# A change to a kernel

A Trainium2 kernel in raw Bass. Each change is traced through the code before it is run; then its result is given, and at the end why.

## The inputs

The reference program's inputs, by name, type and shape:

~~~text
x: float32 [3125, 256]
src: int32 [50000]
dst: int32 [50000]
edge_type_6: int32 [50000]
edge_type_64: int32 [50000]
node_type_3: int32 [3125]
L0_gnn_query_emb: float32 [256]
L0_gnn_Wq: float32 [256, 256]
L0_gnn_bq: float32 [256]
L0_gnn_Wk: float32 [256, 256]
L0_gnn_bk: float32 [256]
L0_gnn_Wv: float32 [256, 256]
L0_gnn_bv: float32 [256]
L0_gnn_rel_w: float32 [64, 64]
L0_gnn_Wo: float32 [256, 256]
L0_gnn_bo: float32 [256]
L0_gnn_gamma: float32 [256]
L0_gnn_beta: float32 [256]
L1_gnn_Wk: float32 [3, 256, 256]
L1_gnn_bk: float32 [3, 256]
L1_gnn_Wq: float32 [3, 256, 256]
L1_gnn_bq: float32 [3, 256]
L1_gnn_Wv: float32 [3, 256, 256]
L1_gnn_bv: float32 [3, 256]
L1_gnn_Wa: float32 [3, 256, 256]
L1_gnn_ba: float32 [3, 256]
L1_gnn_rel_pri: float32 [6, 4]
L1_gnn_rel_att: float32 [6, 4, 64, 64]
L1_gnn_rel_msg: float32 [6, 4, 64, 64]
L1_gnn_skip: float32 [3]
L1_gnn_ln_g: float32 [3, 256]
L1_gnn_ln_b: float32 [3, 256]
~~~

## The kernel

This version passes the check below. Parts that the changes do not touch are left out, as marked.

~~~python
import concourse.bass as bass
from concourse import mybir
from contextlib import ExitStack
FP = mybir.dt.float32
BF = mybir.dt.bfloat16
I32 = mybir.dt.int32
ALU = mybir.AluOpType
ACT = mybir.ActivationFunctionType
AX = mybir.AxisListType
N = 3125
E = 50000
D = 256
H = 4
DK = D // H
NR = 6
NREL = 64
NTY = 3
TROWS = 3 * NTY
P = 125
NT = N // P
ROWS = (slice(0, 112), slice(112, P))
EW = 256
NROW = -(-E // EW)
STEPS = NROW + NT - 1
# ... lines 25 to 37 left out
G = 11
NB = STEPS // G
KROWS = H * G
KVRING = 2 * G
KVW = 2 * D + 8
SUMW = D + 1
FLW = EW + 2
ENDS = 2 * STEPS
EP = 110
EC = ENDS // EP
# ... lines 48 to 55 left out
class Tally:
    def __init__(self, eng, sem):
        self.eng, self.sem, self.n, self.at = eng, sem, 0, 0
    def done(self, ins):
        self.n += 1
        ins.then_inc(self.sem, 1)
        self.eng.wait_ge(self.sem, self.at + self.n)
    def turn(self, i, each):
        self.at, self.n = i * each, 0
def sbuf(ctx, nc, name, shape, dt):
    return ctx.enter_context(nc.sbuf_tensor(name, shape, dt))
def semaphores(ctx, nc, prefix):
    made = []
    def sem(name):
        made.append(nc.alloc_semaphore(prefix + name))
        return made[-1]
    def give_back():
        nc.clear_and_free_semaphores(made)
        nc.all_engine_barrier()
    ctx.callback(give_back)
    return sem
class Persistent:
    def __init__(self, ctx, nc):
        self.ident = sbuf(ctx, nc, "ident_wide", [128, 132], FP)
        self.part = sbuf(ctx, nc, "part", [128, 1], FP)
        self.iota = sbuf(ctx, nc, "iota", [128, PE_ROWS], FP)
        self.ones = sbuf(ctx, nc, "ones", [128, 128], FP)
        self.eps = sbuf(ctx, nc, "eps", [128, 1], FP)
        self.words_q = sbuf(ctx, nc, "words_q", [1, NB], I32)
        self.words_acc = sbuf(ctx, nc, "words_acc", [1, NB], I32)
        self.rowi = sbuf(ctx, nc, "rowi", [Q, 2], I32)
        self.idx = sbuf(ctx, nc, "idx", [128, STEPS, 2], I32)
        self.ecol = sbuf(ctx, nc, "ecol", [128, STEPS, 2], FP)
        self.ncol = sbuf(ctx, nc, "ncol", [128, STEPS, 2], FP)
        self.fcol = sbuf(ctx, nc, "fcol", [128, STEPS, 2], FP)
        self.to_cols = sbuf(ctx, nc, "to_cols", [WP, WC], I32)
        self.word_cols = sbuf(ctx, nc, "word_cols", [WP, WC], I32)
        self.Qs = sbuf(ctx, nc, "Qs", [128, NT, 3, D], BF)
        self.acc_ends = sbuf(ctx, nc, "acc", [128, NT, ACCW], FP)
        self.acc = self.acc_ends[0:P, :, :]
        dram = lambda name, shape, dt: nc.dram_tensor(name, shape, dt, kind="Internal").ap()
        self.edges = dram("edges", [NROW, 4, EW], I32)
        self.meta = dram("meta", [2, STEPS, 2 * EW], BF)
        self.flags = [dram(f"flags{n}", [STEPS, 2, FLW], BF) for n in range(2)]
        self.keys = [dram(f"keys{n}", [1 + ENDS], FP) for n in range(2)]
        self.step_keys = dram("step_keys", [2, Q, 2 * EW], FP)
        self.sums = dram("sums", [STEPS, 2, SUMW], FP)
        self.stat = dram("stat", [2, NB, KROWS, 2], FP)
        self.xd, self.hd, self.x1d, self.h1d = [dram(name, [P, NT, D], FP) for name in ("xd", "hd", "x1d", "h1d")]
        self.type_rowd, self.type_hotd = dram("type_rowd", [1, N], BF), dram("type_hotd", [TROWS, N], BF)
        self.laterd = dram("laterd", [TROWS, 2], FP)
        self.kv0 = dram("kv0", [N + STEPS, 2 * D], FP)
        self.kv1 = dram("kv1", [N * NR, 2 * D], FP)
        self.joint = dram("joint", [N + ENDS, SUMW], FP)
        self.to_flat = dram("to_flat", [NROW * EW], I32)
        self.word_flat = dram("word_flat", [NROW * EW], I32)
# ... lines 112 to 117 stand in the diff
                out=self.words.rearrange("r (e o) -> (r e) o", o=1),
                out_offset=bass.IndirectOffsetOnAxis(ap=self.to_cols[:, c:c + 1], axis=0),
                in_=self.word_cols[:, c:c + 1], in_offset=None).then_inc(self.words_sent, 16)
            self.words_begun = c + 1
# ... lines 122 to 128 left out
def flat(ap):
    return ap.rearrange("p a b -> p (a b)")
# ... lines 131 to 143 left out
def order_phase(nc, g, src, dst, et6, et64):
    with ExitStack() as ctx:
        sb = lambda name, shape, dt: sbuf(ctx, nc, "r_" + name, shape, dt)
        sem = semaphores(ctx, nc, "r_")
        OW = 400
        OP = E // OW
        QF = NROW // 2
        CROWS = 7
        CH, CHUNKS = CROWS * EW, NROW // CROWS
# ... lines 153 to 157 left out
        after = sb("after", [OP, OW], I32)
# ... lines 159 to 166 left out
        keys = sb("keys", [QF, CH], FP)
# ... lines 168 to 203 left out
        def _(sp):
# ... lines 205 to 222 left out
            with sp.If(sort > 0):
                sp.dma_start(fields[:, :, :, :], g.edges.rearrange("(q b) a e -> q b a e", b=2)).then_inc(fields_loaded, 16)
                def load(c, first):
                    if not first:
                        sp.wait_ge(chunk_used, c)
                    sp.dma_start(chunk[:, :, :], g.edges[bass.ds(c * CROWS, CROWS), 0, :].partition_broadcast(QF)) \
                        .then_inc(chunk_loaded, 16)
# ... lines 230 to 314 left out
def setup_phase(nc, g, x, inputs):
    with ExitStack() as ctx:
        sb = lambda name, shape, dt: sbuf(ctx, nc, name, shape, dt)
        ps = lambda name, shape: ctx.enter_context(nc.psum_tensor(name, shape, FP))
        sem = semaphores(ctx, nc, "e_")
# ... lines 320 to 365 left out
        pool_own = sem("pool_own")
# ... lines 367 to 395 left out
        def _(sp):
            sp.dma_start(lasti[0:1, 0:full], g.edges[0:full, 0, EW - 1:EW].rearrange("r a -> a r"),
                         allow_slow_non_contiguous=True).then_inc(last_loaded, 16)
# ... lines 399 to 434 left out
        def _(dve):
# ... lines 436 to 441 left out
            dve.sem_inc(last_ready, 1)
# ... lines 443 to 447 left out
            nc.vector.tensor_scalar(M[:, :], kio[:, :], start[:, 0:1], None, ALU.is_ge).then_inc(m_ready, 1)
# ... lines 449 to 476 left out
            dve.sem_inc(meta_ready, 1)
# ... lines 478 to 499 left out
            dve.sem_inc(flags_ready, 1)
            dve.sem_inc(cols_in_ready, 1)
# ... lines 502 to 505 left out
def regroup_phase(nc, g):
    with ExitStack() as ctx:
        sb = lambda name, shape, dt: sbuf(ctx, nc, "y_" + name, shape, dt)
        sem = semaphores(ctx, nc, "y_")
# ... lines 510 to 518 left out
        from_far = sb("from_far", [Q, 2, EW], FP)
        end_key = sb("end_key", [Q, 2, 2], FP)
# ... lines 521 to 532 stand in the diff
        in_ready = [sem(f"in_ready{n}") for n in range(3)]
        cols_ready = [sem(f"cols_ready{n}") for n in range(3)]
        dve_own = sem("dve_own")
        block = ctx.enter_context(nc.Block())
        @block.sync
# ... lines 538 to 553 stand in the diff
            pool.wait_ge(g.words_sent, 16 * WC)
            for b in range(2):
# ... lines 556 to 561 stand in the diff
                pe.wait_ge(in_ready[n], 1)
                for b in range(2):
                    for f in range(2):
                        ins = nc.tensor.transpose(psT[n][:, (2 * b + f) * Q:(2 * b + f + 1) * Q],
                                                  rows[:, b, f * 128:f * 128 + 128], g.eye(Q))
                ins.then_inc(cols_ready[n], 1)
# ... lines 568 to 574 stand in the diff
            dve.wait_ge(kept_loaded, 32)
            t.done(nc.vector.tensor_scalar(valid[:, :, :], key[:, :, :], 0.0, None, ALU.is_ge))
# ... lines 577 to 582 left out
            dve.sem_inc(in_ready[0], 1)
# ... lines 584 to 601 left out
            dve.sem_inc(keys_ready, 1)
# ... lines 603 to 615 left out
def project_rank_phase(nc, g, inputs, query, Wq, bq, Wk, bk, Wv, bv):
    with ExitStack() as ctx:
        sb = lambda name, shape, dt: sbuf(ctx, nc, name, shape, dt)
        sem = semaphores(ctx, nc, "")
# ... lines 620 to 655 left out
        ksem = semaphores(ctx, nc, "k_")
# ... lines 657 to 667 left out
        before = flat(g.acc_ends[:, :, :])[0:RP, 0:0 + NR * RW].rearrange("p (r e) -> p r e", e=RW)
# ... lines 669 to 672 left out
        to = dst
# ... lines 674 to 680 left out
        edges_loaded = ksem("loaded")
# ... lines 682 to 687 left out
        to_ready = ksem("to_ready")
        words_stored = ksem("stored")
# ... lines 690 to 693 left out
        HALF = 3 * D // 2
# ... lines 695 to 697 left out
        def _(sp):
# ... lines 699 to 704 left out
            sp.dma_start(prev[1:RP, :], g.edges[1:NROW - 1:2, 0, EW - 1:EW],
                         allow_slow_non_contiguous=True).then_inc(edges_loaded, 16)
            sp.dma_start(next_[0:RP - 1, :], g.edges[2:NROW:2, 0, 0:1],
                         allow_slow_non_contiguous=True).then_inc(edges_loaded, 16)
# ... lines 709 to 786 left out
        def _(dve):
# ... lines 788 to 811 left out
            def move(i, u, first):
# ... lines 813 to 817 left out
                for c in range(2):
                    cols = slice(c * HALF, (c + 1) * HALF)
# ... lines 820 to 822 left out
            def rank(part):
# ... lines 824 to 895 left out
                elif part == 32:
                    nc.vector.tensor_tensor(at[:, :], at[:, :], before[:, 0, :], ALU.add)
                    kt.done(nc.vector.tensor_tensor(behind[:, 0, :], behind[:, 0, :], behind[:, 2, :], ALU.add))
                    nc.vector.tensor_tensor(to[:, :], at[:, :], behind[:, 0, :], ALU.add).then_inc(to_ready, 1)
# ... lines 900 to 977 left out
SLOTS_ALL = STEPS + ACC + 1
HOTP = 2
DRAIN = STEPS + SCORE - WEIGH
HOTA = 3
METAR = 4
METAR1 = 6
ENDS_GROUP = (1, 5)
ENDS_SLOTS = 4
SUMS = 3
def at_slot(k, lag):
    return k - lag if 0 <= k - lag < STEPS else None
# ... lines 989 to 995 stand in the diff
        sem = semaphores(ctx, nc, L)
        rows_in = N if layer == 0 else N * NR
        MW = 2 * EW if layer == 0 else EW
        ring = METAR if layer == 0 else METAR1
        per, slots = ENDS_GROUP[layer], ENDS_SLOTS
        ENDR = per * slots
        scale = DK ** -0.5 if layer == 0 else 1.0
        kv = sb("kv", [128, KVRING, 2, KVW], FP)
        meta = sb("meta", [128, ring, 2, MW], BF)
# ... lines 1005 to 1008 left out
        inv = sb("inv", [128, 2 * KROWS], FP)
        fl = sb("fl", [KROWS, 2, 2, FLW], BF)
        fwd = sb("fwd", [KROWS, EW], FP)
        top = sb("top", [KROWS, 2, EW], FP)
        less = sb("less", [KROWS, EW], FP)
        expo = sb("expo", [KROWS, EW], FP)
        run = sb("run", [KROWS, EW], FP)
        total = sb("total", [KROWS, 2, EW], FP)
        ends = sb("ends", [128, ENDR, SUMW], FP)
        relf = sb("relf", [2 * NREL, DK], FP) if layer == 0 else None
        relp = sb("relp", [2 * NREL, 3, DK], BF) if layer == 0 else None
        rel = sb("rel", [2 * NREL, DK], BF) if layer == 0 else None
        psQ = [ctx.enter_context(nc.psum_tensor(f"{L}psQ{s}", [128, 512], FP)) for s in range(2)]
        psR = [ctx.enter_context(nc.psum_tensor(f"{L}psR{s}", [128, 512], FP)) for s in range(2 if layer == 0 else 0)]
# ... lines 1023 to 1053 left out
        ends_stored = [sem(f"ends_stored{u}") for u in range(slots)]
# ... lines 1055 to 1076 left out
        def _(sp):
            if layer == 0:
                for n in range(2):
                    sp.dma_start(relf[n * NREL:(n + 1) * NREL, :], rel_w).then_inc(rel_loaded, 16)
# ... lines 1081 to 1088 left out
            def load_flags(b):
                if b >= 2:
                    sp.wait_ge(total_ready, b - 1)
                for h in range(H):
                    sp.dma_start(fl[h * G:(h + 1) * G, b % 2, :, :], g.flags[layer][b * G:(b + 1) * G, :, :]) \
                        .then_inc(flags_loaded[b % 2], 16)
# ... lines 1095 to 1100 stand in the diff
                b, rest = divmod(k, G)
                if rest == 6 and 0 < b < NB:
# ... lines 1103 to 1114 left out
                if j is not None and j % per == per - 1:
                    u = (j // per) % slots
                    sp.wait_ge(ends_ready, j + 1)
                    sp.dma_start(g.sums[j - per + 1:j + 1].rearrange("k e w -> e k w"),
                                 ends[P:P + 2, u * per:(u + 1) * per, :]).then_inc(ends_stored[u], 16)
            for u in range(slots):
                sp.wait_ge(ends_stored[u], 16 * (STEPS // ENDR))
            for u in range(2):
                sp.wait_ge(stat_stored[u], 32 * (NB // 2))
        @block.scalar
        def _(act):
            def weigh(j, f):
                for h in range(H):
# ... lines 1128 to 1130 left out
            for k in range(SLOTS_ALL):
# ... lines 1132 to 1142 left out
                if j is not None:
                    act.wait_ge(sum_ready, j + 1)
                    if j >= ENDR and j % per == 0:
                        act.wait_ge(ends_stored[(j // per) % slots], 16 * (j // ENDR))
                    nc.scalar.copy(ends[96:PE_ROWS, j % ENDR, :], psA[j % SUMS][96:PE_ROWS, 0:SUMW]).then_inc(ends_ready, 1)
        @block.tensor
        def _(pe):
# ... lines 1150 to 1157 left out
            def relation(j):
# ... lines 1159 to 1161 left out
                for f in range(2):
                    cols = slice(EW + f * 128, EW + f * 128 + 128)
# ... lines 1164 to 1179 left out
            for k in range(SLOTS_ALL):
# ... lines 1181 to 1197 left out
                if b is not None:
                    pe.wait_ge(total_ready, b + 1)
                    for n in range(2):
                        for f in range(2):
                            cols = slice(f * 128, f * 128 + 128)
# ... lines 1203 to 1206 left out
                if j is not None:
# ... lines 1208 to 1213 left out
                    for f in range(2):
                        ins = nc.tensor.matmul(psA[j % SUMS][0:PE_ROWS, 0:SUMW], hota[:, j % HOTA, f, :],
                                               kv[:, j % KVRING, f, D:D + SUMW], start=(f == 0), stop=(f == 1))
                    ins.then_inc(sum_ready, 1)
# ... lines 1218 to 1225 stand in the diff
                t.done(nc.vector.tensor_scalar(relf[:, :], relf[:, :], 0.2, None, ALU.mult))
                for s in range(3):
                    t.done(nc.vector.tensor_copy(relp[:, s, :], relf[:, :]))
# ... lines 1229 to 1232 left out
            dve.sem_inc(start_ready, 1)
# ... lines 1234 to 1241 left out
            def one_hot(j):
# ... lines 1243 to 1245 left out
                dve.wait_ge(meta_loaded[p % ring], (32 if layer == 0 else 16) * (p // ring + 1))
                if p >= HOTP:
                    dve.wait_ge(query_ready, 2 * (p - HOTP) + 2)
                nc.vector.tensor_scalar(hot[:, p % HOTP, :, :], meta[:, p % ring, :, :], g.part[:, 0:1], None,
                                        ALU.is_equal).then_inc(hot_ready, 1)
            def add_relation(j):
                keys = by_head(key_part(j))
# ... lines 1253 to 1257 left out
            def multiply(j):
                keys = key_part(j)
# ... lines 1260 to 1270 left out
            def weigh_late(j):
                dve.wait_ge(weights_ready, j // G + 1)
                values = kv[:, j % KVRING, 1, D:2 * D].rearrange("p (h e) -> p h e", h=H)
                nc.vector.tensor_tensor(values, values, W[:, (j // G) % 2, 1, :, j % G].unsqueeze(2)
                                        .to_broadcast([128, H, DK]), ALU.mult).then_inc(weighted_late, 1)
            def hot_sum(j):
                if j >= HOTA:
                    dve.wait_ge(sum_ready, j - HOTA + 1)
                nc.vector.tensor_tensor(hota[:, j % HOTA, :, :],
                                        g.iota[:, :].unsqueeze(1).to_broadcast([128, 2, PE_ROWS]),
                                        g.ecol[:, j, :].unsqueeze(2).to_broadcast([128, 2, PE_ROWS]),
                                        ALU.is_equal).then_inc(hota_ready, 1)
            def add_up(j, base):
# ... lines 1284 to 1286 left out
                nc.vector.tensor_tensor(acc2[:, bass.ds(base, SUMW)], acc2[:, bass.ds(base, SUMW)],
                                        psA[j % SUMS][0:PE_ROWS, 0:SUMW], ALU.add).then_inc(added, 1)
            def hide(b):
                dve.wait_ge(score_ready, (b + 1) * G)
                s = S[:, b % 2, :, :, :]
                nc.vector.tensor_tensor(s, s, g.ncol[:, b * G:(b + 1) * G, :].rearrange("p k f -> p f k")
                                        .unsqueeze(2).to_broadcast([128, 2, H, G]), ALU.add).then_inc(masked, 1)
# ... lines 1294 to 1304 left out
            def subtract(b):
# ... lines 1306 to 1318 left out
            def invert(b):
                dve.wait_ge(cols_ready, b + 1)
                nc.vector.reciprocal(inv[:, :], psW[:, 2 * KROWS:4 * KROWS]).then_inc(inv_ready, 1)
# ... lines 1322 to 1336 left out
            for k in range(SLOTS_ALL):
# ... lines 1338 to 1358 left out
                in_chain(k, 1, max_back)
# ... lines 1360 to 1366 stand in the diff
        sem = semaphores(ctx, nc, L)
        scale = DK ** -0.5 if layer == 0 else 1.0
# ... lines 1369 to 1378 stand in the diff
        fwd = sb("fwd", [H, ENDS], FP)
        top = sb("top", [H, ENDS], FP)
        part = sb("part", [H, ENDS], FP)
        total = sb("total", [H, ENDS], FP)
        coef = sb("coef", [EP, EC, H], FP)
        lead = sb("lead", [EP, ENDS], FP)
        group = sb("group", [EP, EC, ENDS], FP)
        leadc = sb("leadc", [EP, EC], FP)
        inside = sb("inside", [EP, EC], FP)
        dump = sb("dump", [EP, EC], FP)
        to = sb("to", [EP, EC], FP)
        toi = sb("toi", [EP, EC], I32)
# ... lines 1391 to 1397 stand in the diff
        diff_ready = sem("diff_ready")
# ... lines 1399 to 1401 left out
        group_ready = sem("group_ready")
        scaled = sem("scaled")
        merged = sem("merged")
# ... lines 1405 to 1420 stand in the diff
            sp.dma_start(rows[:, :, :], g.sums.rearrange("k e w -> (k e) w").rearrange("(c p) w -> p c w", p=EP)) \
                .then_inc(rows_loaded, 16)
            load_ahead(sp)
        @block.gpsimd
        def _(pool):
# ... lines 1426 to 1432 stand in the diff
                nc.gpsimd.indirect_dma_start(
                    out=table.rearrange("n (a d) -> (n a) d", a=2) if layer == 0 else table[:, :],
                    out_offset=bass.IndirectOffsetOnAxis(ap=toi[:, c:c + 1], axis=0),
                    in_=final[:, c, :], in_offset=None).then_inc(scattered, 16)
            pool.wait_ge(scattered, 16 * EC)
        @block.scalar
        def _(act):
            act.wait_ge(diff_ready, 1)
            nc.scalar.activation(part[:, :], fwd[:, :], ACT.Exp, scale=scale).then_inc(part_ready, 1)
            for c in range(EC):
                act.wait_ge(merged, c + 1)
                nc.scalar.copy(final[:, c, :], psT[c][0:EP, 0:MW]).then_inc(final_ready, 1)
        @block.tensor
        def _(pe):
# ... lines 1447 to 1452 left out
            pe.wait_ge(group_ready, 1)
            pe.wait_ge(scaled, 1)
            for c in range(EC):
                for n in range(EC):
                    ins = nc.tensor.matmul(psT[c][0:EP, 0:MW], group[:, n, c * EP:(c + 1) * EP], rows[:, n, 0:MW],
                                           start=(n == 0), stop=(n == EC - 1))
                ins.then_inc(merged, 1)
# ... lines 1460 to 1488 stand in the diff
            t.done(nc.vector.tensor_tensor(fwd[:, :], stat[:, 0, :], top[:, :], ALU.subtract))
            dve.sem_inc(diff_ready, 1)
            t.done(nc.vector.tensor_tensor(count[:, :], count[:, :], stat[:, 1, :], ALU.mult))
            dve.wait_ge(part_ready, 1)
            t.done(nc.vector.tensor_tensor(part[:, :], part[:, :], count[:, :], ALU.mult))
            t.done(nc.vector.tensor_tensor_scan(fwd[:, :], link[:, 0:ENDS], part[:, :], 0.0, ALU.mult, ALU.add))
            t.done(nc.vector.tensor_tensor_scan(total[:, ::-1], link[:, ENDS:0:-1], fwd[:, ::-1], 0.0, ALU.mult, ALU.max))
            dve.sem_inc(total_ready, 1)
            dve.wait_ge(cols_ready, 1)
            c2 = coef[:, :, :].rearrange("p c h -> p (c h)")
            t.done(nc.vector.reciprocal(c2, psC[0:EP, EC * H:2 * EC * H]))
            t.done(nc.vector.tensor_tensor(c2, c2, psC[0:EP, 0:EC * H], ALU.mult))
            dve.wait_ge(rows_loaded, 16)
            if layer == 1:
                nc.vector.tensor_tensor(rows[:, :, D:SUMW].rearrange("p c a -> p (c a)"), linkc[:, 0, :], linkc[:, 1, :],
                                        ALU.not_equal)
            for c in range(EC):
                x = rows[:, c, 0:D].rearrange("p (h e) -> p h e", h=H)
                ins = nc.vector.tensor_tensor(x, x, coef[:, c, :].unsqueeze(2).to_broadcast([EP, H, DK]), ALU.mult)
            ins.then_inc(scaled, 1)
class Types:
    def __init__(self, ctx, nc, name):
        self.hot = sbuf(ctx, nc, "type_hot" + name, [TROWS, N], BF)
        self.row = sbuf(ctx, nc, "type_row" + name, [128, N], BF)
        self.of = sbuf(ctx, nc, "type_of" + name, [TROWS, 1], FP)
        self.later = sbuf(ctx, nc, "later" + name, [TROWS, 2], FP)
# ... lines 1515 to 1518 left out
    def load_rows(self, sp, g, sem):
        sp.dma_start(self.hot[:, :], g.type_hotd).then_inc(sem, 16)
        sp.dma_start(self.later[:, :], g.laterd).then_inc(sem, 16)
        sp.dma_start(self.row[:, :], g.type_rowd[0:1, :].rearrange("a n -> (a n)").partition_broadcast(128)).then_inc(sem, 16)
def load_three_times(eng, tensor, rows, sem):
    for s in range(3):
        eng.dma_start(tensor[s * NTY:(s + 1) * NTY, :], rows).then_inc(sem, 16)
# ... lines 1526 to 1530 left out
class EarlyInputs:
    def __init__(self, ctx, nc, weights):
        sb = lambda name, shape, dt: sbuf(ctx, nc, "i_" + name, shape, dt)
        sem = semaphores(ctx, nc, "ei_")
        self.weights = weights
        self.Wo = sb("Wo", [128, 2, D], FP)
        self.bt = sb("b", [TROWS, 3 * D], FP)
        self.R = sb("R", [128, 2, H // 2, NR * DK], FP)
        self.pri = sb("pri", [128, NR, H], FP)
        self.loaded = sem("loaded")
        self.bias_loaded = sem("bias_loaded")
        self.rel_loaded = sem("rel_loaded")
# ... lines 1543 to 1547 left out
    def load_rest(self, sp):
        Wo, bq, bk, bv, _, _, rel_pri = self.weights
        sp.dma_start(self.pri[:, :, :], rel_pri.partition_broadcast(128)).then_inc(self.rel_loaded, 16)
        for n, b in enumerate((bq, bk, bv)):
            load_three_times(sp, self.bt[:, n * D:(n + 1) * D], b, self.bias_loaded)
        sp.dma_start(self.Wo[:, :, :], Wo.rearrange("(c k) n -> k c n", c=2)).then_inc(self.loaded, 16)
class NodeWindows:
    def __init__(self, ctx, nc, g):
        sb = lambda name, shape, dt: sbuf(ctx, nc, "n_" + name, shape, dt)
        sem = semaphores(ctx, nc, "nw_")
        self.x = sb("x", [P, 2 * NU, D], FP)
        self.h = sb("h", [P, 2 * NU, D], FP)
        self.v0 = sb("v0", [P, 2 * NU, D], FP)
        self.Wt = sb("W", [128, D // 128, NTY, 3 * D], FP)
        self.type_rows = g.Qs[:, :, :, :].rearrange("p t s d -> p (t s d)")[:, 0:2 * N].bitcast(I32)
        self.bo, self.gamma, self.beta = sb("bo", [P, D], FP), sb("gamma", [P, D], FP), sb("beta", [P, D], FP)
        self.rows_loaded = sem("rows_loaded")
        self.types_loaded = sem("types_loaded")
        self.w_loaded = sem("w_loaded")
        self.node_loaded = [sem(f"node_loaded{i}") for i in range(NIT)]
    def load_group(self, sp, g, i):
        at = (i % 2) * NU
        for to, rows in ((self.x, g.xd), (self.h, g.hd)):
            for r in ROWS:
                sp.dma_start(to[r, at:at + NU, :], rows[r, i * NU:(i + 1) * NU, :]).then_inc(self.node_loaded[i], 16)
    def load(self, sp, g, node_type, bo, gamma, beta, Wq, Wk, Wv):
        self.load_group(sp, g, 0)
        for to, vec in ((self.bo, bo), (self.gamma, gamma), (self.beta, beta)):
            sp.dma_start(to[:, :], row_bc(vec, P)).then_inc(self.rows_loaded, 16)
        sp.dma_start(self.type_rows, row_bc(node_type, 128)).then_inc(self.types_loaded, 16)
        self.load_group(sp, g, 1)
        for n, W in enumerate((Wq, Wk, Wv)):
            for c in range(D // 128):
                sp.dma_start(self.Wt[:, c, :, n * D:(n + 1) * D], W[:, c * 128:(c + 1) * 128, :].rearrange("t k n -> k t n")) \
                    .then_inc(self.w_loaded, 16)
class Output1Inputs:
    def __init__(self, ctx, nc):
        sb = lambda name, shape, dt: sbuf(ctx, nc, "f_" + name, shape, dt)
        sem = semaphores(ctx, nc, "fi_")
        self.Wt = sb("W", [128, D // 128, NTY, D], FP)
        self.by_type = sb("by_type", [TROWS, 3 * D + 1], FP)
        self.loaded = sem("loaded")
        self.w_loaded = sem("w_loaded")
        self.node_loaded = [sem(f"node_loaded{i}") for i in range(NIT)]
    def load(self, sp, g, ty, Wa, ba, skip, ln_g, ln_b):
        ty.load_rows(sp, g, self.loaded)
        load_three_times(sp, self.by_type[:, 3 * D:3 * D + 1], skip.rearrange("(n a) -> n a", a=1), self.loaded)
        for n, vec in enumerate((ba, ln_g, ln_b)):
            load_three_times(sp, self.by_type[:, n * D:(n + 1) * D], vec, self.loaded)
        for n in range(NTY):
            sp.dma_start(self.Wt[:, :, n, :], Wa[n].rearrange("(c k) n -> k c n", c=D // 128)).then_inc(self.w_loaded, 16)
        for i in range(NIT):
            rows = slice(i * NU, (i + 1) * NU)
            for to, at in ((g.X1, g.x1d), (g.Hn, g.h1d)):
                for r in ROWS:
                    sp.dma_start(to[r, rows, :], at[r, rows, :]).then_inc(self.node_loaded[i], 16)
def output_typed_phase(nc, g, ty, early, win):
    with ExitStack() as ctx:
        sb = lambda name, shape, dt: sbuf(ctx, nc, "t_" + name, shape, dt)
        sem = semaphores(ctx, nc, "t_")
        HALF = 3 * D // 2
# ... lines 1609 to 1632 left out
        loaded, bias_loaded, rel_loaded = early.loaded, early.bias_loaded, early.rel_loaded
# ... lines 1634 to 1670 left out
        kvT_ready = sem("kvT_ready")
# ... lines 1672 to 1678 stand in the diff
        q_free = g.Qs[0:P, :, :, :].rearrange("p t s d -> p (t s d)").bitcast(FP)
        acc_free = flat(g.acc[:, :, :])
# ... lines 1681 to 1691 left out
        def load_values(eng, first, last):
            for u in range(first, last):
                for r in ROWS:
                    eng.dma_start(V0[r, u:u + 1, :], v0t[r, u:u + 1, D:2 * D]).then_inc(v_first[u], 16)
        @block.sync
        def _(sp):
# ... lines 1698 to 1703 left out
            def store_x1(i):
                at = (i % 2) * NU
                sp.wait_ge(x1_ready, (i + 1) * NU)
                for r in ROWS:
# ... lines 1708 to 1713 stand in the diff
                k = s - LATE
# ... lines 1715 to 1728 left out
                if is_tile(k - 1):
                    sp.wait_ge(rel_by_dve, 4 * k)
                    sp.wait_ge(rel_by_act, 4 * k)
                    for r in ROWS:
                        sp.dma_start(table[r, k - 1:k, :], table_tile(k - 1)[r].rearrange("p (a n) -> p a n", a=1)) \
                            .then_inc(stored[(k - 1) % 2], 16)
            sp.wait_ge(types_saved, 48)
# ... lines 1736 to 1748 stand in the diff
            def turn_input(k):
# ... lines 1750 to 1762 left out
            def output(a):
# ... lines 1764 to 1770 left out
            def relate(k, pair):
# ... lines 1772 to 1775 left out
                for m in (2 * pair, 2 * pair + 1):
# ... lines 1777 to 1781 left out
                    nc.tensor.matmul(psR[m % 2][0:P, 0:NR * DK], kvT[rows, k % 2, col * P:(col + 1) * P],
                                     R[rows, m // H, h // 2, :], start=True, stop=True).then_inc(rel_in_psum, 1)
            def product(k):
                pe.wait_ge(hm_ready, k + 1)
                for b in range(2):
                    if k >= 1:
                        pe.wait_ge(qkv_ready, 2 * k - 1 + b)
                    cols = slice(b * HALF, (b + 1) * HALF)
# ... lines 1790 to 1809 left out
            pe.wait_ge(loaded, 16)
# ... lines 1811 to 1828 left out
        def _(dve):
# ... lines 1830 to 1844 left out
            def scale():
                dve.wait_ge(rel_loaded, 16 * (2 * H + 1))
                for h in range(H):
                    rows = slice((h % 2) * DK, (h % 2 + 1) * DK)
                    keys = R[rows, 0, h // 2, :].rearrange("d (r e) -> d r e", r=NR)
# ... lines 1850 to 2050 left out
def layer1_output_phase(nc, g, ty, inputs, out):
    with ExitStack() as ctx:
        sb = lambda name, shape, dt: sbuf(ctx, nc, "f_" + name, shape, dt)
        sem = semaphores(ctx, nc, "f_")
# ... lines 2055 to 2061 left out
        joint = sb("joint", [P, NT, SUMW], FP)
# ... lines 2063 to 2084 left out
        loaded, w_loaded, node_loaded = inputs.loaded, inputs.w_loaded, inputs.node_loaded
# ... lines 2086 to 2110 left out
        stored = [sem(f"stored{u}") for u in range(NU)]
# ... lines 2112 to 2237 left out
        def _(dve):
# ... lines 2239 to 2243 left out
            dve.sem_inc(gate_ready, 1)
# ... lines 2245 to 2264 left out
            def output(a):
# ... lines 2266 to 2277 left out
            def normalise(a):
# ... lines 2279 to 2283 left out
                nc.vector.tensor_scalar(norm[:, a % NU, :], y[:, a % NU, :], mv[:, a % NU, 0:1], rstd[:, a % NU:a % NU + 1],
                                        ALU.subtract, ALU.mult).then_inc(norm_ready, 1)
# ... lines 2286 to 2318 left out
def gnn(nc, x, src, dst, et6, et64, node_type, query, Wq0, bq0, Wk0, bk0, Wv0, bv0, rel_w, Wo, bo, gamma, beta,
        Wk1, bk1, Wq1, bq1, Wv1, bv1, Wa, ba, rel_pri, rel_att, rel_msg, skip, ln_g, ln_b, out):
    with ExitStack() as ctx:
        g = Persistent(ctx, nc)
        order_phase(nc, g, src, dst, et6, et64)
        with ExitStack() as output:
            inputs = EarlyInputs(output, nc, (Wo, bq1, bk1, bv1, rel_att, rel_msg, rel_pri))
            with ExitStack() as early:
# ... lines 2327 to 2343 stand in the diff
        'L0_gnn_beta', 'L1_gnn_Wk', 'L1_gnn_bk', 'L1_gnn_Wq', 'L1_gnn_bq', 'L1_gnn_Wv', 'L1_gnn_bv', 'L1_gnn_Wa',
        'L1_gnn_ba', 'L1_gnn_rel_pri', 'L1_gnn_rel_att', 'L1_gnn_rel_msg', 'L1_gnn_skip', 'L1_gnn_ln_g', 'L1_gnn_ln_b']
def kernel(**inputs):
# ... lines 2347 to 2360 left out
~~~

## The check

Each version is built for the chip and then run in the instruction-level simulator with its race detector on. The run must end, and the outputs must be finite and agree with the reference within bounds. A version can fail by a data race, a semaphore race, a deadlock, NaN or inf, wrong values, a read of memory that it has not written, or a refusal by the build. The simulator fills memory that was never written with NaN and refuses most reads of bytes that still belong to an earlier tile.

## Change 1, to the kernel above

~~~diff
--- before.py
+++ after.py
@@ -112,6 +112,12 @@
         self.words = dram("moved", [NROW, EW], I32)
         self.words_sent = semaphores(ctx, nc, "w_")("words_sent")
         self.words_begun = 0
+        own = semaphores(ctx, nc, "w_")
+        self.table_stored = [own(f"table_stored{u}") for u in range(2)]
+        self.joint_zeroed = own("joint_zeroed")
+    def wait_table(self, eng):
+        for u in range(2):
+            eng.wait_ge(self.table_stored[u], 32 * ((NT + 1 - u) // 2))
     def send_words(self, nc, count):
         for c in range(self.words_begun, min(self.words_begun + count, WC)):
             nc.gpsimd.indirect_dma_start(
@@ -521,12 +527,10 @@
         end_hit = sb("end_hit", [Q, 2, 2, EW], FP)
         ends_in = sb("ends_in", [Q, 2, EW], FP)
         flagb = sb("flagb", [Q, 2, 2, FLW], BF)
-        zero = sb("zero", [P, SUMW], FP)
         psT = [ctx.enter_context(nc.psum_tensor(f"y_psT{n}", [128, 512], FP)) for n in range(3)]
         kept_loaded = sem("kept_loaded")
         words_loaded = [sem(f"words_loaded{b}") for b in range(2)]
-        zero_ready = sem("zero_ready")
-        zeroed = sem("zeroed")
+        acc_zero = sem("acc_zero")
         flags_ready = sem("flags_ready")
         keys_ready = sem("keys_ready")
         stored = sem("stored")
@@ -538,16 +542,12 @@
         def _(sp):
             for n, rows in enumerate((key, dloc)):
                 sp.dma_start(rows[:, :, :].rearrange("q b e -> q (b e)"), g.step_keys[n]).then_inc(kept_loaded, 16)
-            sp.wait_ge(zero_ready, 1)
-            for r in ROWS:
-                sp.dma_start(g.joint[0:N, :].rearrange("(t p) w -> p t w", p=P)[r],
-                             zero[r, :].unsqueeze(1).to_broadcast([r.stop - r.start, NT, SUMW])).then_inc(zeroed, 16)
             sp.wait_ge(flags_ready, 1)
             sp.dma_start(g.flags[1].rearrange("(q b) a e -> q b a e", b=2), flagb[:, :, :, :]).then_inc(stored, 16)
             sp.wait_ge(keys_ready, 1)
             sp.dma_start(g.keys[1][1:1 + ENDS].rearrange("(q b e) -> q b e", b=2, e=2), end_key[:, :, :]).then_inc(stored, 16)
             sp.wait_ge(stored, 32)
-            sp.wait_ge(zeroed, 32)
+            sp.wait_ge(acc_zero, 1)
         @block.gpsimd
         def _(pool):
             g.send_words(nc, WC)
@@ -556,6 +556,8 @@
                 nc.gpsimd.indirect_dma_start(
                     out=word[:, b, :], out_offset=None, in_=g.words[:, :],
                     in_offset=bass.IndirectOffsetOnAxis(ap=g.rowi[:, b:b + 1], axis=0)).then_inc(words_loaded[b], 16)
+            g.wait_table(pool)
+            nc.gpsimd.memset(flat(g.acc_ends[:, :, :]), 0.0).then_inc(acc_zero, 1)
         @block.tensor
         def _(pe):
             for n, rows in enumerate((wordf, first, ends_in)):
@@ -568,7 +570,6 @@
         @block.vector
         def _(dve):
             t = Tally(dve, dve_own)
-            nc.vector.memset(zero[:, :], 0.0).then_inc(zero_ready, 1)
             nc.vector.memset(flagb[:, :, 0, :], 0.0)
             nc.vector.memset(flagb[:, :, 1, :], 1.0)
             t.done(nc.vector.memset(joined[:, :, 0:1], 0.0))
@@ -989,7 +990,7 @@
 def batch_at(k, lag):
     b, rest = divmod(k - CHAIN - lag, G)
     return b if rest == 0 and 0 <= b < NB else None
-def edge_phase(nc, g, layer, table, rel_w):
+def edge_phase(nc, g, layer, table, rel_w, mk):
     L = f"g{layer}_"
     with ExitStack() as ctx:
         sb = lambda name, shape, dt: sbuf(ctx, nc, L + name, shape, dt)
@@ -1095,6 +1096,7 @@
             for p in range(ring):
                 load_meta(p)
             load_flags(0)
+            mk.load(sp, g)
             for k in range(SLOTS_ALL):
                 if k >= 2 and k % 2 == 0 and k // 2 + ring - 1 < STEPS // 2:
                     load_meta(k // 2 + ring - 1)
@@ -1218,8 +1220,8 @@
         @block.vector
         def _(dve):
             t = Tally(dve, dve_own)
-            t.done(nc.vector.memset(flat(g.acc_ends[:, :, :]), 0.0))
             if layer == 0:
+                t.done(nc.vector.memset(flat(g.acc_ends[:, :, :]), 0.0))
                 t.done(nc.vector.memset(kv[:, :, :, 2 * D:2 * D + 1], 1.0))
             if layer == 0:
                 dve.wait_ge(rel_loaded, 32)
@@ -1360,7 +1362,23 @@
                 in_chain(k, 2, sum_forward)
                 in_chain(k, 3, invert)
                 in_chain(k, 3, weights)
-def merge_phase(nc, g, layer, table, load_ahead):
+class MergeKeys:
+    def __init__(self, ctx, nc, layer):
+        sb = lambda name, shape, dt: sbuf(ctx, nc, f"k{layer}_" + name, shape, dt)
+        self.layer = layer
+        self.key4 = sb("key4", [H, 1 + ENDS], FP)
+        self.keyr = sb("keyr", [EP, 1 + ENDS], FP)
+        self.keyc = sb("keyc", [EP, 2, EC], FP)
+        self.linkc = sb("linkc", [EP, 2, EC], FP) if layer == 1 else None
+        self.loaded = semaphores(ctx, nc, f"k{layer}_")("keys_loaded")
+    def load(self, sp, g):
+        sp.dma_start(self.key4[:, :], g.keys[self.layer].partition_broadcast(H)).then_inc(self.loaded, 16)
+        sp.dma_start(self.keyr[:, :], g.keys[0].partition_broadcast(EP)).then_inc(self.loaded, 16)
+        for a, cols in enumerate((self.keyc, self.linkc)[0:1 + self.layer]):
+            for n in range(2):
+                sp.dma_start(cols[:, n, :], g.keys[a][1 - n:1 - n + ENDS].rearrange("(c p) -> p c", p=EP),
+                             allow_slow_non_contiguous=True).then_inc(self.loaded, 16)
+def merge_phase(nc, g, layer, table, mk, load_ahead):
     L = f"j{layer}_"
     with ExitStack() as ctx:
         sb = lambda name, shape, dt: sbuf(ctx, nc, L + name, shape, dt)
@@ -1369,10 +1387,7 @@
         MW = D if layer == 0 else SUMW
         stat = sb("stat", [H, 2, ENDS], FP)
         rows = sb("rows", [EP, EC, SUMW], FP)
-        key4 = sb("key4", [H, 1 + ENDS], FP)
-        keyr = sb("keyr", [EP, 1 + ENDS], FP)
-        keyc = sb("keyc", [EP, 2, EC], FP)
-        linkc = sb("linkc", [EP, 2, EC], FP) if layer == 1 else None
+        key4, keyr, keyc, linkc = mk.key4, mk.keyr, mk.keyc, mk.linkc
         link = sb("link", [H, ENDS + 1], FP)
         link_b = sb("link_b", [H, ENDS + 1], FP)
         count = sb("count", [H, ENDS], FP)
@@ -1391,7 +1406,6 @@
         final = sb("final", [EP, EC, MW], FP)
         psC = ctx.enter_context(nc.psum_tensor(f"{L}psC", [128, 512], FP))
         psT = [ctx.enter_context(nc.psum_tensor(f"{L}psT{c}", [128, 512], FP)) for c in range(EC)]
-        keys_loaded = sem("keys_loaded")
         stat_loaded = sem("stat_loaded")
         rows_loaded = sem("rows_loaded")
         dump_ready = sem("dump_ready")
@@ -1405,16 +1419,28 @@
         final_ready = sem("final_ready")
         to_ready = sem("to_ready")
         scattered = sem("scattered")
+        pool_own = sem("pool_own")
         dve_own = sem("dve_own")
         block = ctx.enter_context(nc.Block())
+        def find_groups(eng, ops, t):
+            t.done(ops.tensor_tensor(lead[:, :], keyr[:, 1:1 + ENDS], keyr[:, 0:ENDS], ALU.not_equal))
+            t.done(ops.scalar_tensor_tensor(lead[:, :], keyr[:, 1:1 + ENDS], 9.0, lead[:, :], ALU.add, ALU.mult))
+            t.done(ops.tensor_scalar(lead[:, :], lead[:, :], -9.0, None, ALU.add))
+            for c in range(EC):
+                ins = ops.tensor_scalar(group[:, c, :], lead[:, :], keyc[:, 0, c:c + 1], None, ALU.is_equal)
+            ins.then_inc(group_ready, 1)
+            t.done(ops.tensor_tensor(leadc[:, :], keyc[:, 0, :], keyc[:, 1, :], ALU.not_equal))
+            t.done(ops.tensor_scalar(inside[:, :], keyc[:, 0, :], 1.0, None, ALU.is_ge))
+            t.done(ops.tensor_tensor(leadc[:, :], leadc[:, :], inside[:, :], ALU.mult))
+            t.done(ops.scalar_tensor_tensor(leadc[:, :], keyc[:, 0, :], float(N), leadc[:, :], ALU.is_le, ALU.mult))
+            t.done(ops.tensor_scalar(to[:, :], keyc[:, 0, :], 2.0 - layer, -1.0, ALU.mult, ALU.add))
+            t.done(ops.tensor_tensor(to[:, :], to[:, :], dump[:, :], ALU.subtract))
+            t.done(ops.tensor_tensor(to[:, :], to[:, :], leadc[:, :], ALU.mult))
+            t.done(ops.tensor_tensor(to[:, :], to[:, :], dump[:, :], ALU.add))
+            t.done(ops.tensor_copy(toi[:, :], to[:, :]))
+            eng.sem_inc(to_ready, 1)
         @block.sync
         def _(sp):
-            sp.dma_start(key4[:, :], g.keys[layer].partition_broadcast(H)).then_inc(keys_loaded, 16)
-            sp.dma_start(keyr[:, :], g.keys[0].partition_broadcast(EP)).then_inc(keys_loaded, 16)
-            for a, cols in enumerate((keyc, linkc)[0:1 + layer]):
-                for n in range(2):
-                    sp.dma_start(cols[:, n, :], g.keys[a][1 - n:1 - n + ENDS].rearrange("(c p) -> p c", p=EP),
-                                 allow_slow_non_contiguous=True).then_inc(keys_loaded, 16)
             for n in range(2):
                 sp.dma_start(stat[:, n, :].rearrange("h (b w) -> h b w", b=NB),
                              g.stat[n].rearrange("b (h k) e -> h b (k e)", h=H)).then_inc(stat_loaded, 16)
@@ -1426,7 +1452,11 @@
             nc.gpsimd.iota(dump[:, :], pattern=[[EP, EC]], base=(2 - layer) * N, channel_multiplier=1,
                            allow_small_or_imprecise_dtypes=True).then_inc(dump_ready, 1)
             if layer == 0:
-                g.send_words(nc, 14)
+                g.send_words(nc, 18)
+            else:
+                pool.wait_ge(mk.loaded, 96)
+                pool.wait_ge(dump_ready, 1)
+                find_groups(pool, nc.gpsimd, Tally(pool, pool_own))
             pool.wait_ge(to_ready, 1)
             for c in range(EC):
                 pool.wait_ge(final_ready, c + 1)
@@ -1460,29 +1490,15 @@
         @block.vector
         def _(dve):
             t = Tally(dve, dve_own)
-            dve.wait_ge(keys_loaded, 64 + 32 * layer)
+            dve.wait_ge(mk.loaded, 64 + 32 * layer)
             t.done(nc.vector.memset(link[:, :], 0.0))
             t.done(nc.vector.tensor_tensor(link[:, 1:ENDS], key4[:, 2:1 + ENDS], key4[:, 1:ENDS], ALU.is_equal))
             t.done(nc.vector.tensor_scalar(link_b[:, :], link[:, :], BIG, -BIG, ALU.mult, ALU.add))
             t.done(nc.vector.memset(count[:, :], 1.0))
             t.done(nc.vector.tensor_scalar(count[:, 0:ENDS:2], link[:, 1:ENDS:2], -1.0, 1.0, ALU.mult, ALU.add))
-            t.done(nc.vector.tensor_tensor(lead[:, :], keyr[:, 1:1 + ENDS], keyr[:, 0:ENDS], ALU.not_equal))
-            t.done(nc.vector.scalar_tensor_tensor(lead[:, :], keyr[:, 1:1 + ENDS], 9.0, lead[:, :], ALU.add, ALU.mult))
-            t.done(nc.vector.tensor_scalar(lead[:, :], lead[:, :], -9.0, None, ALU.add))
-            for c in range(EC):
-                ins = nc.vector.tensor_scalar(group[:, c, :], lead[:, :], keyc[:, 0, c:c + 1], None, ALU.is_equal)
-            ins.then_inc(group_ready, 1)
-            t.done(nc.vector.tensor_tensor(leadc[:, :], keyc[:, 0, :], keyc[:, 1, :], ALU.not_equal))
-            t.done(nc.vector.tensor_scalar(inside[:, :], keyc[:, 0, :], 1.0, None, ALU.is_ge))
-            t.done(nc.vector.tensor_tensor(leadc[:, :], leadc[:, :], inside[:, :], ALU.mult))
-            t.done(nc.vector.scalar_tensor_tensor(leadc[:, :], keyc[:, 0, :], float(N), leadc[:, :], ALU.is_le, ALU.mult))
-            t.done(nc.vector.tensor_scalar(to[:, :], keyc[:, 0, :], 2.0 - layer, -1.0, ALU.mult, ALU.add))
-            dve.wait_ge(dump_ready, 1)
-            t.done(nc.vector.tensor_tensor(to[:, :], to[:, :], dump[:, :], ALU.subtract))
-            t.done(nc.vector.tensor_tensor(to[:, :], to[:, :], leadc[:, :], ALU.mult))
-            t.done(nc.vector.tensor_tensor(to[:, :], to[:, :], dump[:, :], ALU.add))
-            t.done(nc.vector.tensor_copy(toi[:, :], to[:, :]))
-            dve.sem_inc(to_ready, 1)
+            if layer == 0:
+                dve.wait_ge(dump_ready, 1)
+                find_groups(dve, nc.vector, t)
             dve.wait_ge(stat_loaded, 32)
             t.done(nc.vector.tensor_tensor_scan(fwd[:, :], link_b[:, 0:ENDS], stat[:, 0, :], -BIG, ALU.add, ALU.max))
             t.done(nc.vector.tensor_tensor_scan(top[:, ::-1], link_b[:, ENDS:0:-1], fwd[:, ::-1], -BIG, ALU.add, ALU.max))
@@ -1672,7 +1688,9 @@
         rel_in_psum = sem("rel_in_psum")
         rel_by_dve = sem("rel_by_dve")
         rel_by_act = sem("rel_by_act")
-        stored = [sem(f"stored{u}") for u in range(2)]
+        stored = g.table_stored
+        zero = sb("zero", [P, SUMW], FP)
+        zero_ready = sem("zero_ready")
         block = ctx.enter_context(nc.Block())
         v0t = g.kv0[0:N, :].rearrange("(t p) d -> p t d", p=P)
         table = g.kv1.rearrange("(t p r) d -> p t (r d)", p=P, r=NR)
@@ -1708,6 +1726,12 @@
                     sp.dma_start(g.x1d[r, i * NU:(i + 1) * NU, :], X[r, at:at + NU, :]).then_inc(x1_stored, 16)
             load_group(1)
             for s in range(NT + LATE + 1):
+                if s == 3:
+                    sp.wait_ge(zero_ready, 1)
+                    for r in ROWS:
+                        sp.dma_start(g.joint[0:N, :].rearrange("(t p) w -> p t w", p=P)[r],
+                                     zero[r, :].unsqueeze(1).to_broadcast([r.stop - r.start, NT, SUMW])) \
+                            .then_inc(g.joint_zeroed, 16)
                 if s == LATE:
                     sp.wait_ge(bias_ready, 1)
                     ty.store_rows(sp, g, types_saved)
@@ -1736,13 +1760,13 @@
             sp.wait_ge(x1_stored, 32 * NIT)
             for u in range(NU):
                 sp.wait_ge(h_stored[u], 32 * NIT)
-            for u in range(2):
-                sp.wait_ge(stored[u], 32 * ((NT + 1 - u) // 2))
+            sp.wait_ge(g.joint_zeroed, 32)
         def table_slot_free(eng, k):
             if k >= 2:
                 eng.wait_ge(stored[k % 2], 32 * (k // 2))
         @block.gpsimd
         def _(pool):
+            nc.gpsimd.memset(zero[:, :], 0.0).then_inc(zero_ready, 1)
             g.send_words(nc, WC)
         @block.tensor
         def _(pe):
@@ -2327,17 +2351,19 @@
                 g.node_tensors(early, nc, "0")
                 setup_phase(nc, g, x, inputs)
                 project_rank_phase(nc, g, inputs, query, Wq0, bq0, Wk0, bk0, Wv0, bv0)
-            edge_phase(nc, g, 0, g.kv0, rel_w)
+            mk = MergeKeys(output, nc, 0)
+            edge_phase(nc, g, 0, g.kv0, rel_w, mk)
             ty = Types(output, nc, "0")
             win = NodeWindows(output, nc, g)
-            merge_phase(nc, g, 0, g.kv0, lambda sp: win.load(sp, g, node_type, bo, gamma, beta, Wq1, Wk1, Wv1))
+            merge_phase(nc, g, 0, g.kv0, mk, lambda sp: win.load(sp, g, node_type, bo, gamma, beta, Wq1, Wk1, Wv1))
             output_typed_phase(nc, g, ty, inputs, win)
         regroup_phase(nc, g)
-        edge_phase(nc, g, 1, g.kv1, None)
+        mk = MergeKeys(ctx, nc, 1)
+        edge_phase(nc, g, 1, g.kv1, None, mk)
         g.node_tensors(ctx, nc, "2")
         ty = Types(ctx, nc, "1")
         inputs = Output1Inputs(ctx, nc)
-        merge_phase(nc, g, 1, g.joint, lambda sp: inputs.load(sp, g, ty, Wa, ba, skip, ln_g, ln_b))
+        merge_phase(nc, g, 1, g.joint, mk, lambda sp: inputs.load(sp, g, ty, Wa, ba, skip, ln_g, ln_b))
         layer1_output_phase(nc, g, ty, inputs, out)
 _INS = ['x', 'src', 'dst', 'edge_type_6', 'edge_type_64', 'node_type_3', 'L0_gnn_query_emb', 'L0_gnn_Wq', 'L0_gnn_bq',
         'L0_gnn_Wk', 'L0_gnn_bk', 'L0_gnn_Wv', 'L0_gnn_bv', 'L0_gnn_rel_w', 'L0_gnn_Wo', 'L0_gnn_bo', 'L0_gnn_gamma',
~~~

### Trace

**Step 1. The hunks, in order.**
- `Persistent`: semaphores `table_stored[0..1]` and `joint_zeroed`, plus `wait_table`.
- `regroup_phase`: `zero`, its memset and the joint-zeroing DMAs leave. Pool waits for the table, then memsets all of `g.acc_ends`, raising `acc_zero`; SP waits for that.
- `edge_phase`: takes `mk` and calls `mk.load` after `load_flags(0)`. The `acc_ends` memset stays only in layer 0.
- `MergeKeys`: new class with `key4`, `keyr`, `keyc`, `linkc` and `keys_loaded`, allocated before the edge phase.
- `merge_phase`: the key buffers come from `mk`; `find_groups` runs on Vector in layer 0 and on Pool in layer 1; `send_words` goes from 14 to 18.
- `output_typed_phase`: `stored` is the persistent pair; `zero` is memset on Pool and SP zeroes `joint` at `s == 3`; the final table wait leaves.
- `gnn`: builds `mk` in `output` for layer 0 and in `ctx` for layer 1.

**Step 2. Table counts.** Each tile does two DMAs (`for r in ROWS`) of 16 on `stored[(k - 1) % 2]`. Of 25 tiles, 13 are even and 12 odd: 416 and 384. `wait_table` asks 32*(26//2) = 416 and 32*(25//2) = 384. The counts match, and the semaphores live in the outer context, so nothing clears them between phases.

**Step 3. Can the last table stores outlive their source bytes?** The final wait left the typed phase, so those DMAs may still be reading while regroup starts. `table_tile` is defined in left-out lines. `acc_free = flat(g.acc[:, :, :])` is persistent: at least 25*257 = 6425 floats, which holds two tiles of 6*512 = 3072. Pool's `g.wait_table(pool)` stands directly before its memset of that region. Whether the tiles are there is not printed; no fault is shown. Readers of `kv1` come after `sp.wait_ge(acc_zero, 1)`, itself behind the table wait.

**Step 4. Zeroing.** Pool writes `zero` and raises `zero_ready`; SP waits for 1, then sends two DMAs, 32 on `joint_zeroed`, and waits for 32 before the phase ends. `zero` is therefore not released under its reader. Layer 1's accumulator is zeroed in regroup and SP holds that block until `acc_zero`. In layer 0 the memset remains on Vector.

**Step 5. Key loads.** Layer 0: `key4`, `keyr` and two column loads, 4*16 = 64. Layer 1: six loads, 96. The waits are `64 + 32 * layer` on Vector and 96 on Pool, both full totals. `keys[1]`, but for its first word, is stored in regroup, which then waits for the store with `sp.wait_ge(stored, 32)`; `keys[0]` is written before either edge phase in lines not all printed.

**Step 6. Pool's `find_groups`.** Pool waits for 96 keys and for `dump_ready`. Each dependent step has a `t.done` wait on `pool_own`, which matters since the Trainium skill says, on its GPSIMD page, that consecutive Pool instructions are no barrier between cores. The four `group` writes are independent; each core takes them in turn and the last one's completion covers all cores. `toi` is finished before `to_ready`. Operands are all SBUF, so no PSUM rule is touched. Whether the builder takes `scalar_tensor_tensor` on Pool is not stated. Vector in layer 1 touches `linkc` only to read it.

**Step 7. Does the longer life of the keys fit in SBUF?** `mk` now coexists with the edge buffers. New bytes per partition: 441*4 + 441*4 + 2*4*4 = 3560, with ENDS = 440 and EC = 4; layer 1 adds `linkc`, 32, for 3592. `key4` has 4 partitions, yet the allocator reserves its bytes on all 128.

Persistent: `ident` 528, `part` 4, `iota` 508 (PE_ROWS taken as P + 2 = 127), `ones` 512, `eps` 4, words 160, `rowi` 8, `idx` 1760, three columns 5280. `to_cols` and `word_cols` cover 196*256 = 50176 words on at most 128 partitions, so at least 392 columns each, 3136 together. `Qs` is 38400; `acc` at least 25*257*4 = 25700. Sum 76000.

`EarlyInputs`, alive in layer 0: 2048 + 3072 + 6144 + 96 = 11360.

**Step 8. Layer 0 edge buffers.** `kv` 22*2*520*4 = 91520; `meta` 4*2*512*2 = 8192; `inv` 352; `fl` 2064; `fwd` 1024; `top` 2048; `less`, `expo`, `run` 3072; `total` 2048; `ends` 4*257*4 = 4112; `relf`, `relp`, `rel` 768. That is 115200. Lines 1005 to 1008 are left out, but the uses give shapes: `hot` 2*2*512*2 = 4096 in bf16, `hota` 3*2*127*4 = 3048, `S` and `W` 704 each, 8552 in all. Edge total 123752.

Before: 76000 + 11360 + 123752 = 211112. After: 214672.

The SBUF page of the Trainium skill gives 224 KiB less 16 KiB of descriptor scratch, about 208 KiB, which is 212992. The old total fits with 1880 to spare; the new one is over by 1680. Were `hota` bf16, 1524 would come off, leaving 213148, still over.

**Step 9. Layer 1 as a cross-check.** `meta` 6*2*256*2 = 6144, `hot` 2048, `ends` 20*257*4 = 20560, no relation buffers: 91520 + 6144 + 2048 + 3048 + 1408 + 352 + 2064 + 1024 + 2048 + 3072 + 2048 + 20560 = 135336. With 76000 that was 211336, also just under 212992. With 3592 more it is at least 214928, over by more than 1900. Both old layers sitting just below the same figure agrees with that limit. The context's construction, which could alter the scratch size, is left out.

**Step 10. Weighing.** The waits and counts traced close, apart from the unseen place of `table_tile`. The riskiest ordering is the late table store, covered by `g.wait_table(pool)`. The space overrun would arise at build time on every schedule, so it ranks first: the allocation in the layer 0 edge phase is expected to find no room. The remaining doubt is the exact limit and the inferred sizes.

Verdict before the run: the build refuses it (chance of passing: 30 in 100).

### Result

The version was refused by the build.

~~~text
AssertionError: ran out of SBUF while allocating tensor g0_ends (dt.float32[128, 4, 257]); need 4112B, have 2304B (base=227040, top=229344)
  line 2355, in gnn: edge_phase(nc, g, 0, g.kv0, rel_w, mk)
  line 1018, in edge_phase: ends = sb("ends", [128, ENDR, SUMW], FP)
  line 996, in <lambda>: sb = lambda name, shape, dt: sbuf(ctx, nc, L + name, shape, dt)
  line 66, in sbuf: return ctx.enter_context(nc.sbuf_tensor(name, shape, dt))
~~~

## Trying a fix

Steps 7 and 8 found it. `g0_ends` needs 4112 bytes and has 2304, short by 1808; the relation tensors after it need 768 more, 2576 in all. Returning only `key4` and `keyr` to the merge phase frees 3528, while the small column tensors stay early.

~~~diff
--- before.py
+++ after.py
@@ -1367,12 +1367,8 @@
         sb = lambda name, shape, dt: sbuf(ctx, nc, f"k{layer}_" + name, shape, dt)
         self.layer = layer
-        self.key4 = sb("key4", [H, 1 + ENDS], FP)
-        self.keyr = sb("keyr", [EP, 1 + ENDS], FP)
         self.keyc = sb("keyc", [EP, 2, EC], FP)
         self.linkc = sb("linkc", [EP, 2, EC], FP) if layer == 1 else None
         self.loaded = semaphores(ctx, nc, f"k{layer}_")("keys_loaded")
     def load(self, sp, g):
-        sp.dma_start(self.key4[:, :], g.keys[self.layer].partition_broadcast(H)).then_inc(self.loaded, 16)
-        sp.dma_start(self.keyr[:, :], g.keys[0].partition_broadcast(EP)).then_inc(self.loaded, 16)
         for a, cols in enumerate((self.keyc, self.linkc)[0:1 + self.layer]):
             for n in range(2):
@@ -1388,5 +1384,7 @@
         stat = sb("stat", [H, 2, ENDS], FP)
         rows = sb("rows", [EP, EC, SUMW], FP)
-        key4, keyr, keyc, linkc = mk.key4, mk.keyr, mk.keyc, mk.linkc
+        key4 = sb("key4", [H, 1 + ENDS], FP)
+        keyr = sb("keyr", [EP, 1 + ENDS], FP)
+        keyc, linkc = mk.keyc, mk.linkc
         link = sb("link", [H, ENDS + 1], FP)
         link_b = sb("link_b", [H, ENDS + 1], FP)
@@ -1442,4 +1440,6 @@
         @block.sync
         def _(sp):
+            sp.dma_start(key4[:, :], g.keys[layer].partition_broadcast(H)).then_inc(mk.loaded, 16)
+            sp.dma_start(keyr[:, :], g.keys[0].partition_broadcast(EP)).then_inc(mk.loaded, 16)
             for n in range(2):
                 sp.dma_start(stat[:, n, :].rearrange("h (b w) -> h b w", b=NB),
~~~

The early keys shrink to 32 bytes in layer 0 and 64 in layer 1, so both edge phases should fit. The full counts stay 64 and 96 on `mk.loaded`, split over two phases. Hidden risks remain: `scalar_tensor_tensor` on Pool may be refused, and the 1028-byte `zero` of `output_typed_phase` may not fit beside left-out tensors. Chance of passing: 66 in 100.

The patched version was refused by the build.

~~~text
AssertionError: tensor_tensor on nc.gpsimd: not_equal with in0 dt.float32, in1 dt.float32 and out dt.float32 has no Pool-engine datapath: with a floating-point out the Pool engine runs only pow, or add, subtract and mult on floating-point inputs (neuron-cc: NCC_IBIR766 "the Pool engine only supports pow/add/subtract/mult for float TensorTensor", or NCC_IXCG966 / NCC_IXCG083 when in0 is a 32- or 64-bit integer); use nc.vector.tensor_tensor
  line 2366, in gnn: merge_phase(nc, g, 1, g.joint, mk, lambda sp: inputs.load(sp, g, ty, Wa, ba, skip, ln_g, ln_b))
  line 1450, in merge_phase: @block.gpsimd
  line 1459, in _: find_groups(pool, nc.gpsimd, Tally(pool, pool_own))
  line 1424, in find_groups: t.done(ops.tensor_tensor(lead[:, :], keyr[:, 1:1 + ENDS], keyr[:, 0:ENDS], ALU.not_equal))
~~~

### A second try, on top of the first

The first fault is gone: layer 1's edge phase now allocates, and a second fault that the space overrun hid shows. In layer 1 the Pool block calls `find_groups(pool, nc.gpsimd, Tally(pool, pool_own))`. Its first operation is `not_equal` over the float32 `keyr` into the float32 `lead`. The message allows a Pool `tensor_tensor` with a floating-point output only pow, or add, subtract and mult. `leadc` makes the same comparison of the float32 `keyc` columns and would be refused next. The change moved this code from Vector to Pool. The repair issues the comparisons on Vector. Moving the entire `find_groups` keeps its chain on one engine, with `dve_own` ordering each result, whereas a split would need new waits and rely on untested Pool operations.

~~~diff
--- before.py
+++ after.py
@@ -1418,5 +1418,4 @@
         to_ready = sem("to_ready")
         scattered = sem("scattered")
-        pool_own = sem("pool_own")
         dve_own = sem("dve_own")
         block = ctx.enter_context(nc.Block())
@@ -1454,8 +1453,4 @@
             if layer == 0:
                 g.send_words(nc, 18)
-            else:
-                pool.wait_ge(mk.loaded, 96)
-                pool.wait_ge(dump_ready, 1)
-                find_groups(pool, nc.gpsimd, Tally(pool, pool_own))
             pool.wait_ge(to_ready, 1)
             for c in range(EC):
@@ -1497,7 +1492,6 @@
             t.done(nc.vector.memset(count[:, :], 1.0))
             t.done(nc.vector.tensor_scalar(count[:, 0:ENDS:2], link[:, 1:ENDS:2], -1.0, 1.0, ALU.mult, ALU.add))
-            if layer == 0:
-                dve.wait_ge(dump_ready, 1)
-                find_groups(dve, nc.vector, t)
+            dve.wait_ge(dump_ready, 1)
+            find_groups(dve, nc.vector, t)
             dve.wait_ge(stat_loaded, 32)
             t.done(nc.vector.tensor_tensor_scan(fwd[:, :], link_b[:, 0:ENDS], stat[:, 0, :], -BIG, ALU.add, ALU.max))
~~~

Both layers now take the Vector path that layer 0 already built. Vector waits for all 96 key increments and for `dump_ready`, and Pool raises the latter before it waits for `to_ready`, so no cycle arises. Every build step up to layer 1's merge has passed. What remains is `layer1_output_phase` at build time, with 64 bytes of `mk` still held, and a possible race around the delayed table wait or the zeroing. Chance of passing: 77 in 100.

The patched version passed the check.

The last result confirms that the patched version builds and runs clean under the check; it was not run on a chip. The patch cures both faults. It gives up the early `key4` and `keyr` loads and the move of `find_groups` to Pool, but keeps the early column loads, the new zeroing and the later table wait. "would be refused next" is unproven: `scalar_tensor_tensor` on Pool comes before the `leadc` comparison. "What remains is `layer1_output_phase` at build time" leaves out the rest of layer 1's `merge_phase`, since the build had stopped inside it, at `find_groups`.

## Why change 1 failed

The rule that decides the first fault, that all buffers live at once must fit one partition, comes from the build's message. Before the change the keys were made inside `merge_phase`, after the edge buffers were released.

The second fault's rule is the build's too: an engine must have a datapath for the operation at its operand types, and Pool has none for a float comparison by `tensor_tensor`. Before the change Vector issued it in both layers.

On a chip. The build refuses this version, so no program exists and nothing reaches a chip.

The trace in hindsight. Step 7 put the keys beside the edge buffers and step 8 added the bytes; the first fault was found. The second was not: step 6 asked only about `scalar_tensor_tensor` on Pool and passed over `not_equal`.

False in step 8: "over by 1680". By the message and the printed `relf`, `relp` and `rel`, the printed allocations were 2576 short. Its "1880 to spare" for the old total is too high as well: 3560 - 2576 = 984, before any padding.

Step 8 rested on left-out lines for `hot`, `hota`, `S` and `W`, and step 7 on a least size for `to_cols` and `word_cols`. Step 9's layer 1 overrun was not run: the patched version holds only the column keys there. Step 3's place of `table_tile` is not printed, though the patched version's run found no fault there; `scalar_tensor_tensor` on Pool stays open. Step 6's reason for the `t.done` waits does not apply: the GPSIMD page speaks of partitions that a different core wrote, while every operand of `find_groups` begins at row 0 of its tensor, so of what Pool wrote, each core reads only rows it wrote itself.

To carry over. When buffers are moved to an outer context so that they can be loaded early, add their bytes to everything live in the phase they now span, and count the allocations still to come there. When code moves to another engine, check each operation and its dtypes against what that engine can run.
